# A change to a kernel

A Trainium2 kernel in Tile. Each change is traced through the code before it is run; then its result is given, and at the end why.

## The inputs

From the reference program:

~~~python
kernel_name = 'mk_rec_standalone_d1_rec_eca47e'
def setup_inputs(seed: int = 0):
    np.random.seed(seed)
    _w = jnp.asarray
    def _rec_inputs():
        import jax
        import jax.numpy as jnp
        _rk = jax.random.key(seed)
        r_x = -0.000520686 + 1.00062 * jax.random.normal(jax.random.fold_in(_rk, 1), (4096, 32, 16), jnp.float32)
        return r_x
    r_x = _rec_inputs()
    def _L0_rec_setup():
        import jax, jax.numpy as jnp
        import numpy as np
        EPS = 1e-05
        ROWS, FIELDS, EMB = (4096, 32, 16)
        def _batchnorm(h, gamma, beta):
            mean = jnp.mean(h, axis=(0, 2), keepdims=True)
            var = jnp.var(h, axis=(0, 2), keepdims=True)
            return (h - mean) * jax.lax.rsqrt(var + EPS) * gamma[None, :, None] + beta[None, :, None]
        def _cin_layer(out, x, W, b, gamma, beta):
            r, _, e = x.shape
            h = jnp.einsum('rne,rfe->rnfe', out, x).reshape(r, -1, e)
            h = jnp.einsum('rce,oc->roe', h, W) + b[None, :, None]
            return _batchnorm(h, gamma, beta)
        key = jax.random.key(seed)
        k = jax.random.split(key, 5)
        x = jax.random.normal(k[0], (ROWS, FIELDS, EMB), dtype=jnp.float32)
        W1 = jax.random.normal(k[1], (128, 1024), dtype=jnp.float32) * (1.0 / np.sqrt(1024))
        b1 = jax.random.normal(k[2], (128,), dtype=jnp.float32) * 0.01
        W2 = jax.random.normal(k[3], (128, 2048), dtype=jnp.float32) * (1.0 / np.sqrt(2048))
        b2 = jax.random.normal(k[4], (128,), dtype=jnp.float32) * 0.01
        g1 = jnp.ones((128,), jnp.float32)
        beta1 = jnp.zeros((128,), jnp.float32)
        g2 = jnp.ones((128,), jnp.float32)
        beta2 = jnp.zeros((128,), jnp.float32)
        return {'x': x, 'W1': W1, 'b1': b1, 'g1': g1, 'beta1': beta1, 'W2': W2, 'b2': b2, 'g2': g2, 'beta2': beta2}
    _L0_rec_all = _L0_rec_setup()
    _L0_rec_in = {k: v for k, v in _L0_rec_all.items() if k in ('W1', 'b1', 'g1', 'beta1', 'W2', 'b2', 'g2', 'beta2', )}
    del _L0_rec_all
    return {
        "r_x": r_x,
        "L0_rec_W1": _L0_rec_in["W1"],
        "L0_rec_b1": _L0_rec_in["b1"],
        "L0_rec_g1": _L0_rec_in["g1"],
        "L0_rec_beta1": _L0_rec_in["beta1"],
        "L0_rec_W2": _L0_rec_in["W2"],
        "L0_rec_b2": _L0_rec_in["b2"],
        "L0_rec_g2": _L0_rec_in["g2"],
        "L0_rec_beta2": _L0_rec_in["beta2"],
    }
~~~

## The kernel

This version passes the check below.

~~~python
from contextlib import ExitStack
import concourse.bass as bass
import concourse.tile as tile
from concourse import mybir
from concourse._compat import with_exitstack
FP = mybir.dt.float32
BF = mybir.dt.bfloat16
AF = mybir.ActivationFunctionType
ALU = mybir.AluOpType
AX = mybir.AxisListType
P = 128
ROWS, FIELDS, EMB = 4096, 32, 16
SITES = ROWS * EMB
T = 1024
NT = SITES // T
BLK = 512
KEEP = 64
EPS = 1e-5
OFF_A, OFF_B, OFF_D = (1, 1), (0, 5), (18, -3)
XROWS = 50
SB = 8
PARTS = [(0, 3), (48, 3), (96, 2)]
FIRST1, LAST1 = [512, 512], [512, 256, 256]
START, MID = 11, (20, 6)
FIRST2, LAST2 = [256, 256, 512], [512, 256, 256]
def fields(off):
    return [
        (off[0] + (2 * gh + gl) * off[1] + i) % FIELDS
        for gh in range(2) for i in range(FIELDS) for gl in range(2)
    ]
def pairs():
    a, b, d = (fields(o) for o in (OFF_A, OFF_B, OFF_D))
    c = b[64:] + b[:64]
    return [list(zip(*xy)) for xy in ((a, b), (a, d), (c, d), (b, d))]
SQUARES = next(m for m, c in enumerate(pairs()) if any(n == f for n, f in c))
def segments(first, last):
    found = []
    for t in range(NT):
        c = 0
        for w in first if t == 0 else last if t == NT - 1 else [T]:
            found.append((t, c, w))
            c += w
    return found
def blocks(w):
    return [slice(k, min(k + BLK, w)) for k in range(0, w, BLK)]
@with_exitstack
def tile_cin(ctx: ExitStack, tc: tile.TileContext, x, w1, w2, wl, bn, sel, out):
    nc = tc.nc
    const = ctx.enter_context(tc.tile_pool(name="const", bufs=1))
    dram = ctx.enter_context(tc.tile_pool(name="dram", bufs=1, space=bass.MemoryType.DRAM))
    psum = ctx.enter_context(tc.tile_pool(name="psum", bufs=4, space=bass.MemoryType.PSUM))
    xpool = ctx.enter_context(tc.tile_pool(name="xpool", bufs=4))
    rpool = ctx.enter_context(tc.tile_pool(name="rpool", bufs=9))
    ppool = ctx.enter_context(tc.tile_pool(name="ppool", bufs=2))
    qpool = ctx.enter_context(tc.tile_pool(name="qpool", bufs=4))
    zpool = ctx.enter_context(tc.tile_pool(name="zpool", bufs=5))
    ctx.enter_context(tc.manual_schedule())
    def ctile(name, shape, dtype=FP):
        return const.tile(shape, dtype, tag=name, name=name)
    def xat(t, row, col, dims):
        return bass.AP(x.tensor, x.offset + (t * XROWS + row) * T + col, dims)
    w1_sb = ctile("w1", [P, 4, P])
    w1m_sb = ctile("w1m", [P, 4, P])
    small = ctile("small", [P, 10 + SB])
    w2_sb = ctile("w2", [P, 16, P])
    sel_sb = ctile("sel", [KEEP, P + 8])
    wl1_sb = ctile("wl1", [P, P], BF)
    zeros = ctile("zeros", [P, BLK], BF)
    wl2_sb = ctile("wl2", [P, SB, P], BF)
    d1 = const.tile([P, ROWS // 2], FP, tag="d", name="d1")
    columns = [small[:, k : k + 1] for k in range(10 + SB)]
    (b1, g1, beta1, b2, g2, beta2, unequal), part, mine = columns[:7], columns[7:10], columns[10:]
    def pair_weights(m):
        if m == SQUARES:
            nc.vector.scalar_tensor_tensor(
                w1_sb[:, m, :], w1m_sb[:, m, :], unequal, w1_sb[:, m, :], ALU.mult, ALU.add
            )
        else:
            nc.vector.tensor_tensor(w1_sb[:, m, :], w1_sb[:, m, :], w1m_sb[:, m, :], ALU.add)
    def split(value, first, second, third, rest):
        nc.scalar.copy(first, value)
        yield
        nc.vector.tensor_tensor(rest, value, first, ALU.subtract)
        nc.scalar.copy(second, rest)
        yield
        nc.vector.tensor_tensor(third, rest, second, ALU.subtract)
    def leftover_weights():
        wl_sb = rpool.tile([P, T], FP, tag="r", name="wl")[:, : 4 * P].rearrange("p (a b c) -> p a b c", a=2, b=2)
        nc.gpsimd.dma_start(wl_sb, wl)
        yield
        w = rpool.tile([P, T], FP, tag="r", name="wlw")[:, : 2 * P].rearrange("p (a c) -> p a c", a=2)
        rest = rpool.tile([P, T], FP, tag="r", name="wlr")[:, : 2 * P].rearrange("p (a c) -> p a c", a=2)
        p = ppool.tile([P, 3, T], BF, tag="p3", name="wlp")[:, :, : 2 * P].rearrange("p k (a c) -> p k a c", a=2)
        nc.vector.tensor_tensor(w, wl_sb[:, :, 0, :], wl_sb[:, :, 1, :], ALU.add)
        yield from split(w, p[:, 0], p[:, 1], p[:, 2], rest)
        nc.vector.tensor_scalar(wl1_sb, p[:, 0, 0], part[0], None, ALU.mult)
        for k in (1, 2):
            nc.vector.scalar_tensor_tensor(wl1_sb, p[:, k, 0], part[k], wl1_sb, ALU.mult, ALU.add)
        for g in range(SB):
            if g == 2:
                yield
            nc.vector.tensor_scalar(wl2_sb[:, g, :], p[:, 2, 1], mine[g], None, ALU.mult)
        yield
    def keep_warm(n):
        ps = psum.tile([P, T], FP, tag="ps", name="warm")
        for _ in range(n):
            nc.tensor.matmul(ps[:, :BLK], zeros[:, :P], zeros, start=True, stop=True)
    count = {}
    def statistics(ps, w, stats):
        for b in blocks(w):
            n = count.get(id(stats), 0)
            nc.vector.bn_stats(stats[:, n, :], ps[:, b])
            count[id(stats)] = n + 1
    def sums(d, row, h):
        w = h.shape[1]
        nc.vector.tensor_reduce(
            d[:, row : row + w // EMB], h.rearrange("p (r e) -> p r e", e=EMB), AX.X, ALU.add
        )
    def batchnorm(stats, bias, gamma, beta, l):
        mv, ve, sd, r, rg, c, mean = (
            ctile(f"{n}{l}", [P, 2 if n == "mv" else 1]) for n in ("mv", "ve", "sd", "r", "rg", "c", "mean")
        )
        ss = ctile(f"ss{l}", [P, 3])
        nc.vector.bn_aggr(mv, stats.rearrange("p a b -> p (a b)"))
        nc.vector.tensor_scalar(ve, mv[:, 1:2], EPS, None, ALU.add)
        nc.scalar.activation(sd, ve, AF.Sqrt)
        nc.vector.tensor_scalar(mean, mv[:, 0:1], bias, -1.0, ALU.add, ALU.mult)
        nc.vector.reciprocal(r, sd)
        nc.vector.tensor_scalar(c, r, r, ve, ALU.mult, ALU.mult)
        nc.vector.tensor_scalar(rg, r, gamma, None, ALU.mult)
        nc.vector.tensor_scalar(c, c, -0.5, 1.5, ALU.mult, ALU.add)
        nc.vector.tensor_tensor(ss[:, 0:1], rg, c, ALU.mult)
        nc.vector.scalar_tensor_tensor(ss[:, 1:2], mean, ss[:, 0:1], beta, ALU.mult, ALU.add)
        return ss
    h = [dram.tile([KEEP, T], FP, tag=f"h{t}", name=f"h{t}") for t in range(NT)]
    segs = segments(FIRST1, LAST1)
    N = len(segs)
    stats1 = const.tile([P, sum(len(blocks(w)) for *_, w in segs), 6], FP, tag="stats", name="stats1")
    xs, zs, pss, ls, ps3, qs, ds = {}, {}, {}, {}, {}, {}, {}
    def load1(s):
        t, c0, w = segs[s]
        xt = xs[s] = xpool.tile([P, 4, T], FP, tag="x", name="xt")
        for k, off in ((2, OFF_B), (0, OFF_A), (3, OFF_D)):
            for gh in range(2):
                nc.sync.dma_start(
                    xt[KEEP * gh : KEEP * (gh + 1), k, :w],
                    xat(t, off[0] + 2 * gh * off[1], c0, [[T, FIELDS], [off[1] * T, 2], [1, w]]),
                )
    def load_leftover(t, c0, w):
        ls[t, c0] = [rpool.tile([P, T], FP, tag="r", name="l") for _ in range(2)]
        for k, l in enumerate(ls[t, c0]):
            nc.sync.dma_start(l[:, :w], xat(t, 16 * k, c0, [[XROWS * T, SB], [T, 16], [1, w]]))
    def leftover(t, c0, w):
        if t not in ps3:
            ps3[t] = ppool.tile([P, 3, T], BF, tag="p3", name="p3")
        p3 = ps3[t][:, :, c0 : c0 + w]
        l, m = (one[:, :w] for one in ls.pop((t, c0)))
        nc.vector.tensor_tensor(l, l, m, ALU.mult)
        yield from split(l, p3[:, 0], p3[:, 1], p3[:, 2], m)
    def spread(s, queue=nc.sync):
        t, c0, w = segs[s]
        q = qs[s] = qpool.tile([P, T], BF, tag="q", name="q")
        g = 16 * (t % SB)
        for k, (row, copies) in enumerate(PARTS):
            src = ps3[t - t % SB][g : g + 16, k, c0 : c0 + w]
            queue.dma_start(
                q[row : row + 16 * copies, :w], src.unsqueeze(1).to_broadcast([16, copies, w])
            )
    def turn(s):
        xt, w = xs[s], segs[s][2]
        nc.scalar.copy(xt[:KEEP, 1, :w], xt[KEEP:, 2, :w])
        nc.scalar.copy(xt[KEEP:, 1, :w], xt[:KEEP, 2, :w])
    def products1(s):
        xt, w = xs.pop(s), segs[s][2]
        zs[s] = []
        for u, (one, two) in enumerate(((0, slice(2, 4)), (3, slice(1, 3)))):
            z = zpool.tile([P, 2, T], FP, tag="z", name="z")
            if s == 0:
                for k in range(2):
                    pair_weights(2 * u + k)
                    nc.vector.tensor_tensor(z[:, k, :w], xt[:, one, :w], xt[:, two, :w][:, k, :], ALU.mult)
            else:
                nc.vector.tensor_tensor(
                    z[:, :, :w], xt[:, one, :w].unsqueeze(1).to_broadcast([P, 2, w]), xt[:, two, :w], ALU.mult
                )
            zs[s] += [z[:, 0, :], z[:, 1, :]]
    def matmul1(s):
        ps = pss[s] = psum.tile([P, T], FP, tag="ps", name="ps")
        for b in blocks(segs[s][2]):
            for m, z in enumerate(zs[s]):
                nc.tensor.matmul(ps[:, b], w1_sb[:, m, :], z[:, b], start=(m == 0), stop=False)
        del zs[s]
    def matmul1_leftover(s):
        t, c0, w = segs[s]
        ps, q, p3 = pss[s], qs.pop(s), ps3[t - t % SB][:, 2, c0 : c0 + w]
        for b in blocks(w):
            nc.tensor.matmul(ps[:, b], wl1_sb, q[:, b], start=False, stop=False)
            nc.tensor.matmul(ps[:, b], wl2_sb[:, t % SB, :], p3[:, b], start=False, stop=True)
    def finish1(s):
        t, c0, w = segs[s]
        ps = pss.pop(s)
        statistics(ps, w, stats1)
        kt = rpool.tile([P, T], FP, tag="r", name="kt")
        nc.scalar.activation(kt[:KEEP, :w], ps[:KEEP, :w], AF.Identity, bias=b1[:KEEP])
        nc.gpsimd.dma_start(h[t][:, c0 : c0 + w], kt[:KEEP, :w])
        half, odd = t // 2, t % 2
        if not odd and c0 == 0:
            ds[half] = rpool.tile([P, T], FP, tag="r", name="dt")
        nc.scalar.activation(
            ds[half][KEEP * odd : KEEP * (odd + 1), c0 : c0 + w], ps[KEEP:, :w], AF.Identity, bias=b1[KEEP:]
        )
    def sums1(s):
        t, c0, w = segs[s]
        if t % 2 and c0 + w == T:
            sums(d1, t // 2 * (T // EMB), ds.pop(t // 2))
    segs2 = segments(FIRST2, LAST2)
    N2 = len(segs2)
    bs, rs = {}, {}
    def load2(s):
        t, c0, w = segs2[s]
        bs[s] = xpool.tile([P, 4, T], FP, tag="x", name="b")
        nc.sync.dma_start(bs[s][:, :, :w], xat(t, 0, c0, [[0, 16], [T, FIELDS], [1, w]]))
        for i in range(4):
            r = rs[s, i] = rpool.tile([P, T], FP, tag="r", name="r")
            src = h[t][16 * i : 16 * (i + 1), c0 : c0 + w]
            nc.sync.dma_start(r[:, :w], src.unsqueeze(1).to_broadcast([16, 8, w]))
    one = ctile("one", [P, 1])
    nc.vector.memset(one, 1.0)
    nc.vector.memset(zeros, 0.0)
    nc.scalar.activation(one, one, AF.Sqrt)
    nc.gpsimd.dma_start(w1_sb[:, 0, :], w1[0, :, 0, :])
    nc.gpsimd.dma_start(w1m_sb[:, 0, :], w1[1, :, 0, :])
    nc.gpsimd.dma_start(w1_sb[:, 1:, :], w1[0, :, 1:, :])
    nc.gpsimd.dma_start(w1m_sb[:, 1:, :], w1[1, :, 1:, :])
    nc.gpsimd.dma_start(small, bn)
    weights = leftover_weights()
    next(weights)
    lead = len(FIRST1) + 2
    parts = [leftover(*segs[s]) for s in range(len(FIRST1))]
    for s in range(3):
        load1(s)
    for s in range(len(FIRST1)):
        load_leftover(*segs[s])
    load1(3)
    keep_warm(START)
    for s in range(lead):
        turn(s)
        products1(s)
        matmul1(s)
        if s < 2:
            next(weights)
            if s == 1:
                next(weights)
        if s >= 2:
            next(parts[0], None)
            next(parts[1], None)
    for p in parts:
        next(p, None)
    for s in range(lead, lead + 2):
        load1(s)
    for s in range(lead):
        spread(s, nc.gpsimd if s % 2 else nc.sync)
    load1(lead + 2)
    load_leftover(SB, 0, T)
    spread(lead)
    spread(lead + 1)
    turn(lead)
    products1(lead)
    next(weights, None)
    turn(lead + 1)
    for s in range(lead):
        matmul1_leftover(s)
        finish1(s)
        sums1(s)
    parts = leftover(SB, 0, T)
    for s in range(lead, N):
        t, c0, w = segs[s]
        if s + 3 < N:
            load1(s + 3)
        if t % SB == 0 and t + SB < NT:
            load_leftover(t + SB, 0, T)
            parts = leftover(t + SB, 0, T)
        if s + 2 < N:
            spread(s + 2)
        if 12 <= t < 20:
            m = 2 * (t - 12)
            nc.sync.dma_start(w2_sb[:, m : m + 2, :], w2[:, m : m + 2, :])
        if t == 20:
            nc.sync.dma_start(sel_sb, sel)
        if s == N - 2:
            load2(0)
        if s + 2 < N:
            turn(s + 2)
        if s + 1 < N:
            products1(s + 1)
        if t == 4 or t % SB in (1, 3, 5):
            next(parts, None)
        matmul1(s)
        matmul1_leftover(s)
        if s > lead:
            finish1(s - 1)
            sums1(s - 1)
    finish1(N - 1)
    keep_warm(MID[0])
    ss1 = batchnorm(stats1, b1, g1, beta1, 1)
    ssm = ctile("ssm", [KEEP, 4, 2])
    nc.vector.tensor_tensor(
        ssm,
        ss1[:KEEP, 0:2].unsqueeze(1).to_broadcast([KEEP, 4, 2]),
        sel_sb[:, P:].rearrange("p (i k) -> p i k", k=2),
        ALU.mult,
    )
    ps_ss = psum.tile([P, T], FP, tag="ps", name="ps_ss")
    nc.tensor.matmul(ps_ss[:, :8], sel_sb[:, :P], ssm.rearrange("p i k -> p (i k)"), start=True, stop=True)
    keep_warm(MID[1])
    ssa = ctile("ssa", [P, 4, 2])
    nc.vector.tensor_copy(ssa.rearrange("p i k -> p (i k)"), ps_ss[:, :8])
    def normalize(s, i):
        r, w = rs[s, i], segs2[s][2]
        nc.scalar.activation(r[:, :w], r[:, :w], AF.Identity, scale=ssa[:, i, 0:1], bias=ssa[:, i, 1:2])
    def unit2(s, i, g):
        w = segs2[s][2]
        ps, r, b = pss[s], rs[s, i], bs[s]
        z = zpool.tile([P, 2, T], FP, tag="z", name="z")
        nc.vector.tensor_tensor(
            z[:, :, :w], r[:, :w].unsqueeze(1).to_broadcast([P, 2, w]), b[:, 2 * g : 2 * g + 2, :w], ALU.mult
        )
        for j in range(2):
            m = 4 * i + 2 * g + j
            for k in blocks(w):
                nc.tensor.matmul(ps[:, k], w2_sb[:, m, :], z[:, j, k], start=(m == 0), stop=(m == 15))
    def sums2(s):
        t, c0, w = segs2[s]
        sums(d2, (t * T + c0) // EMB, pss.pop(s)[:, :w])
    for i in range(4):
        normalize(0, i)
    for s in range(N2):
        pss[s] = psum.tile([P, T], FP, tag="ps", name="ps")
        if s + 1 < N2:
            load2(s + 1)
        for i in range(4):
            for g in range(2):
                unit2(s, i, g)
            if s + 1 < N2:
                normalize(s + 1, i)
            if i == 1 and s >= 1:
                if s == 1:
                    d2 = const.tile([P, ROWS], FP, tag="d2", name="d2")
                    stats2 = const.tile(
                        [P, sum(len(blocks(w)) for *_, w in segs2), 6], FP, tag="stats", name="stats2"
                    )
                statistics(pss[s - 1], segs2[s - 1][2], stats2)
                sums2(s - 1)
            if s == 0 and i == 0:
                sums1(N - 1)
                direct = ctile("direct", [P, 2])
                for odd in range(2):
                    to = slice(KEEP * odd, KEEP * (odd + 1))
                    nc.vector.tensor_copy(direct[to, 0:1], ss1[KEEP:, 0:1])
                    nc.vector.tensor_scalar(direct[to, 1:2], ss1[KEEP:, 1:2], float(EMB), None, ALU.mult)
                nc.gpsimd.tensor_scalar(d1, d1, direct[:, 0:1], direct[:, 1:2], ALU.mult, ALU.add)
                for odd in range(2):
                    nc.gpsimd.dma_start(
                        out[:KEEP].rearrange("p (t o r) -> p t o r", o=2, r=T // EMB)[:, :, odd, :],
                        d1[KEEP * odd : KEEP * (odd + 1)].rearrange("p (t r) -> p t r", r=T // EMB),
                    )
    statistics(pss[N2 - 1], segs2[-1][2], stats2)
    ss2 = batchnorm(stats2, b2, g2, beta2, 2)
    sums2(N2 - 1)
    bs2 = ctile("bs2", [P, 1])
    nc.vector.scalar_tensor_tensor(bs2, b2, ss2[:, 0:1], ss2[:, 1:2], ALU.mult, ALU.add)
    nc.vector.tensor_scalar(ss2[:, 2:3], bs2, float(EMB), None, ALU.mult)
    c = 0
    for q, n in enumerate((256, 768, 1024, 1024, 1024)):
        o = d2[:, c : c + n]
        nc.vector.tensor_scalar(o, o, ss2[:, 0:1], ss2[:, 2:3], ALU.mult, ALU.add)
        (nc.sync if q % 2 == 0 else nc.scalar).dma_start(out[KEEP:, c : c + n], o)
        c += n
def kernel(**inputs):
    import numpy as np
    import concourse.bacc as bacc
    from concourse.bass_utils import run_bass_kernel_spmd
    x = np.asarray(inputs["r_x"])
    w1 = np.asarray(inputs["L0_rec_W1"])
    w2 = np.asarray(inputs["L0_rec_W2"])
    xt = x.reshape(NT, T // EMB, FIELDS, EMB).transpose(0, 2, 1, 3).reshape(NT, FIELDS, T)
    xt = np.concatenate([xt, xt[:, : XROWS - FIELDS]], axis=1)
    w1nf = w1.reshape(P, FIELDS, FIELDS).transpose(1, 2, 0)
    idx = np.array(pairs()).transpose(2, 1, 0)
    w1t = np.stack([w1nf[idx[0], idx[1]], w1nf[idx[1], idx[0]]])
    p = np.arange(P)
    i1 = np.concatenate([np.repeat(np.arange(16), copies) for _, copies in PARTS])
    k1 = np.concatenate([np.tile(np.arange(copies), 16) for _, copies in PARTS])
    wlt = np.stack([np.stack([w1nf[i, i + 16], w1nf[i + 16, i]], axis=1) for i in (i1, p % 16)], axis=1)
    w2t = np.ascontiguousarray(w2.reshape(P, 4, 16, 8, 4).transpose(2, 3, 1, 4, 0)).reshape(P, 16, P)
    rows = np.zeros((P, 4 + SB), np.float32)
    rows[:, 0] = [n != f for n, f in pairs()[SQUARES]]
    rows[p, 1 + k1] = 1.0
    rows[p, 4 + p // 16] = 1.0
    bn = np.stack(
        [np.asarray(inputs[f"L0_rec_{k}"]) for k in ("b1", "g1", "beta1", "b2", "g2", "beta2")], axis=1
    )
    bn = np.concatenate([bn, rows], axis=1)
    n = np.arange(KEEP)
    sel = np.zeros((KEEP, P + 8), np.float32)
    sel[:, :P] = n[:, None] % 16 == p // 8
    sel[:, P:] = n[:, None] // 16 == np.arange(8) // 2
    nc = bacc.Bacc("TRN2", target_bir_lowering=False, num_devices=1)
    arrays, args = {}, []
    for name, a in (("x", xt), ("w1", w1t), ("w2", w2t), ("wl", wlt), ("bn", bn), ("sel", sel)):
        a = np.ascontiguousarray(a)
        arrays[f"in_{name}"] = a
        args.append(
            nc.dram_tensor(f"in_{name}", a.shape, mybir.dt.from_np(a.dtype), kind="ExternalInput").ap()
        )
    out = nc.dram_tensor("out", (KEEP + P, ROWS), FP, kind="ExternalOutput").ap()
    with tile.TileContext(nc) as tc:
        tile_cin(tc, *args, out)
    r = run_bass_kernel_spmd(nc, [arrays], core_ids=[0])
    return np.ascontiguousarray(r.results[0]["out"].T)
~~~

## The check

Each version is built for the chip and then run in the instruction-level simulator with its race detector on. The run must end, and the outputs must be finite and agree with the reference within bounds. A version can fail by a data race, a semaphore race, a deadlock, NaN or inf, wrong values, a read of memory that it has not written, or a refusal by the build. The simulator fills memory that was never written with NaN and refuses most reads of bytes that still belong to an earlier tile. Tile gives a tile its slot at its first write; tiles of one tag take their slots in the order in which the code first writes them, while other ready work may be reordered; a deadlock over slots is found when the kernel is built.

## Change 1, to the kernel above

~~~diff
--- before.py
+++ after.py
@@ -22,7 +22,7 @@
 PARTS = [(0, 3), (48, 3), (96, 2)]
 FIRST1, LAST1 = [512, 512], [512, 256, 256]
 START, MID = 11, (20, 6)
-FIRST2, LAST2 = [256, 256, 512], [512, 256, 256]
+FIRST2, LAST2 = [256, 768], [512, 256, 256]
 def fields(off):
     return [
         (off[0] + (2 * gh + gl) * off[1] + i) % FIELDS
@@ -49,8 +49,8 @@
     const = ctx.enter_context(tc.tile_pool(name="const", bufs=1))
     dram = ctx.enter_context(tc.tile_pool(name="dram", bufs=1, space=bass.MemoryType.DRAM))
     psum = ctx.enter_context(tc.tile_pool(name="psum", bufs=4, space=bass.MemoryType.PSUM))
-    xpool = ctx.enter_context(tc.tile_pool(name="xpool", bufs=4))
-    rpool = ctx.enter_context(tc.tile_pool(name="rpool", bufs=9))
+    xpool = ctx.enter_context(tc.tile_pool(name="xpool", bufs=5))
+    rpool = ctx.enter_context(tc.tile_pool(name="rpool", bufs=5))
     ppool = ctx.enter_context(tc.tile_pool(name="ppool", bufs=2))
     qpool = ctx.enter_context(tc.tile_pool(name="qpool", bufs=4))
     zpool = ctx.enter_context(tc.tile_pool(name="zpool", bufs=5))
@@ -116,20 +116,24 @@
         nc.vector.tensor_reduce(
             d[:, row : row + w // EMB], h.rearrange("p (r e) -> p r e", e=EMB), AX.X, ALU.add
         )
-    def batchnorm(stats, bias, gamma, beta, l):
+    def batchnorm(stats, bias, gamma, beta, l, summed=False):
         mv, ve, sd, r, rg, c, mean = (
             ctile(f"{n}{l}", [P, 2 if n == "mv" else 1]) for n in ("mv", "ve", "sd", "r", "rg", "c", "mean")
         )
-        ss = ctile(f"ss{l}", [P, 3])
+        ss = ctile(f"ss{l}", [P, 2])
         nc.vector.bn_aggr(mv, stats.rearrange("p a b -> p (a b)"))
         nc.vector.tensor_scalar(ve, mv[:, 1:2], EPS, None, ALU.add)
         nc.scalar.activation(sd, ve, AF.Sqrt)
         nc.vector.tensor_scalar(mean, mv[:, 0:1], bias, -1.0, ALU.add, ALU.mult)
+        if summed:
+            nc.vector.tensor_scalar(mean, mean, bias, float(EMB), ALU.add, ALU.mult)
+            sumbeta = ctile("sumbeta", [P, 1])
+            nc.vector.tensor_scalar(sumbeta, beta, float(EMB), None, ALU.mult)
+            beta = sumbeta
         nc.vector.reciprocal(r, sd)
         nc.vector.tensor_scalar(c, r, r, ve, ALU.mult, ALU.mult)
-        nc.vector.tensor_scalar(rg, r, gamma, None, ALU.mult)
-        nc.vector.tensor_scalar(c, c, -0.5, 1.5, ALU.mult, ALU.add)
-        nc.vector.tensor_tensor(ss[:, 0:1], rg, c, ALU.mult)
+        nc.vector.tensor_scalar(rg, r, gamma, -0.5, ALU.mult, ALU.mult)
+        nc.vector.scalar_tensor_tensor(ss[:, 0:1], c, -3.0, rg, ALU.add, ALU.mult)
         nc.vector.scalar_tensor_tensor(ss[:, 1:2], mean, ss[:, 0:1], beta, ALU.mult, ALU.add)
         return ss
     h = [dram.tile([KEEP, T], FP, tag=f"h{t}", name=f"h{t}") for t in range(NT)]
@@ -202,7 +206,7 @@
         statistics(ps, w, stats1)
         kt = rpool.tile([P, T], FP, tag="r", name="kt")
         nc.scalar.activation(kt[:KEEP, :w], ps[:KEEP, :w], AF.Identity, bias=b1[:KEEP])
-        nc.gpsimd.dma_start(h[t][:, c0 : c0 + w], kt[:KEEP, :w])
+        nc.sync.dma_start(h[t][:, c0 : c0 + w], kt[:KEEP, :w])
         half, odd = t // 2, t % 2
         if not odd and c0 == 0:
             ds[half] = rpool.tile([P, T], FP, tag="r", name="dt")
@@ -220,10 +224,14 @@
         t, c0, w = segs2[s]
         bs[s] = xpool.tile([P, 4, T], FP, tag="x", name="b")
         nc.sync.dma_start(bs[s][:, :, :w], xat(t, 0, c0, [[0, 16], [T, FIELDS], [1, w]]))
-        for i in range(4):
-            r = rs[s, i] = rpool.tile([P, T], FP, tag="r", name="r")
-            src = h[t][16 * i : 16 * (i + 1), c0 : c0 + w]
-            nc.sync.dma_start(r[:, :w], src.unsqueeze(1).to_broadcast([16, 8, w]))
+        r = rs[s] = xpool.tile([P, 4, T], FP, tag="x", name="r")
+        src = h[t].rearrange("(n i) c -> n i c", i=4)
+        if w == T:
+            src = src.rearrange("n i c -> n (i c)").unsqueeze(1).to_broadcast([16, 8, 4 * T])
+            nc.sync.dma_start(r.rearrange("p i c -> p (i c)"), src)
+        else:
+            for i in range(4):
+                nc.sync.dma_start(r[:, i, :w], src[:, i, c0 : c0 + w].unsqueeze(1).to_broadcast([16, 8, w]))
     one = ctile("one", [P, 1])
     nc.vector.memset(one, 1.0)
     nc.vector.memset(zeros, 0.0)
@@ -316,11 +324,11 @@
     ssa = ctile("ssa", [P, 4, 2])
     nc.vector.tensor_copy(ssa.rearrange("p i k -> p (i k)"), ps_ss[:, :8])
     def normalize(s, i):
-        r, w = rs[s, i], segs2[s][2]
+        r, w = rs[s][:, i], segs2[s][2]
         nc.scalar.activation(r[:, :w], r[:, :w], AF.Identity, scale=ssa[:, i, 0:1], bias=ssa[:, i, 1:2])
     def unit2(s, i, g):
         w = segs2[s][2]
-        ps, r, b = pss[s], rs[s, i], bs[s]
+        ps, r, b = pss[s], rs[s][:, i], bs[s]
         z = zpool.tile([P, 2, T], FP, tag="z", name="z")
         nc.vector.tensor_tensor(
             z[:, :, :w], r[:, :w].unsqueeze(1).to_broadcast([P, 2, w]), b[:, 2 * g : 2 * g + 2, :w], ALU.mult
@@ -365,15 +373,12 @@
                         d1[KEEP * odd : KEEP * (odd + 1)].rearrange("p (t r) -> p t r", r=T // EMB),
                     )
     statistics(pss[N2 - 1], segs2[-1][2], stats2)
-    ss2 = batchnorm(stats2, b2, g2, beta2, 2)
+    ss2 = batchnorm(stats2, b2, g2, beta2, 2, summed=True)
     sums2(N2 - 1)
-    bs2 = ctile("bs2", [P, 1])
-    nc.vector.scalar_tensor_tensor(bs2, b2, ss2[:, 0:1], ss2[:, 1:2], ALU.mult, ALU.add)
-    nc.vector.tensor_scalar(ss2[:, 2:3], bs2, float(EMB), None, ALU.mult)
     c = 0
     for q, n in enumerate((256, 768, 1024, 1024, 1024)):
         o = d2[:, c : c + n]
-        nc.vector.tensor_scalar(o, o, ss2[:, 0:1], ss2[:, 2:3], ALU.mult, ALU.add)
+        nc.vector.tensor_scalar(o, o, ss2[:, 0:1], ss2[:, 1:2], ALU.mult, ALU.add)
         (nc.sync if q % 2 == 0 else nc.scalar).dma_start(out[KEEP:, c : c + n], o)
         c += n
 def kernel(**inputs):
@@ -402,9 +407,12 @@
     )
     bn = np.concatenate([bn, rows], axis=1)
     n = np.arange(KEEP)
+    order = np.concatenate([n % 4 * 16 + n // 4, np.arange(KEEP, P)])
+    w1t, wlt = w1t[..., order], wlt[..., order]
+    bn[:, :3] = bn[order, :3]
     sel = np.zeros((KEEP, P + 8), np.float32)
-    sel[:, :P] = n[:, None] % 16 == p // 8
-    sel[:, P:] = n[:, None] // 16 == np.arange(8) // 2
+    sel[:, :P] = n[:, None] // 4 == p // 8
+    sel[:, P:] = n[:, None] % 4 == np.arange(8) // 2
     nc = bacc.Bacc("TRN2", target_bir_lowering=False, num_devices=1)
     arrays, args = {}, []
     for name, a in (("x", xt), ("w1", w1t), ("w2", w2t), ("wl", wlt), ("bn", bn), ("sel", sel)):
~~~

### Trace

1. Hunks, in the diff's order.
   - `FIRST2` goes from three widths to `[256, 768]`. It touches layer 2 segments, `stats2` rows and the PSUM halves used.
   - `xpool` goes from 4 to 5 slots and `rpool` from 9 to 5. Tags `x` and `r`.
   - `batchnorm` gains `summed`, shrinks `ss` to two columns, and folds the Newton step. Constants `mean`, `c`, `rg`, `sumbeta`.
   - `finish1` stores `h` from `nc.sync` instead of `nc.gpsimd`.
   - `load2` puts its four `r` tiles into one `x` tile `[P, 4, T]`, read from `h` as `(n i) c`.
   - `normalize` and `unit2` index `rs[s][:, i]`.
   - The tail drops `bs2` and uses `ss2[:, 1:2]`.
   - The host permutes the first 64 channels of `w1t`, `wlt`, `bn[:, :3]`, and rewrites `sel`.

2. `FIRST2`. Segments at t = 0 are (0, 0, 256) and (0, 256, 768). `blocks(768)` gives 0:512 and 512:768. Each matmul output stays in one 2 KiB bank, since 512 fp32 fill a bank. The `stats2` rows are 1 + 2 + 62·2 + (1 + 1 + 1) = 130, as with the old widths (1 + 1 + 1 at the front). `sums2` starts row (0 + 256)//16 = 16 and writes 48 columns, reaching column 64, where t = 1 starts. The shapes agree.

3. Space. An `x` slot is 4·1024·4 = 16 KiB and an `r` slot is 4 KiB. The change is +16 KiB and −4·4 = −16 KiB, so it is neutral. `sumbeta` replaces `bs2` and `ss` loses a column each. No growth.

4. `rpool` at 5: which `r` tiles are live at once? Every `rpool.tile` carries `tag="r"`, so the order of first writes has to be followed from the start.
   - `weights = leftover_weights()` and `next(weights)` run to the first `yield`: `nc.gpsimd.dma_start(wl_sb, wl)` first-writes `wl`. Slot 1.
   - `for s in range(len(FIRST1)): load_leftover(*segs[s])` with `FIRST1 = [512, 512]` runs twice. Each call makes two tiles, `[rpool.tile(...) for _ in range(2)]`, each written by a sync DMA. Slots 2, 3, 4, 5.
   - In the lead loop at s = 0, `next(weights)` resumes and reaches `nc.vector.tensor_tensor(w, wl_sb[:, :, 0, :], wl_sb[:, :, 1, :], ALU.add)`. This is the first write of `wlw`, the sixth `r` tile.
   With nine slots the peak was `wl`, four `l`, `wlw`, `wlr` = 7. With five, a slot must come free before `wlw` is written.

5. Which of the five can be released before that write?
   - `wl` is read by that very addition. Its release follows the addition, so its slot cannot serve the addition's output.
   - The four `l` tiles are consumed only by `leftover`, created as `parts` and first advanced under `if s >= 2: next(parts[0], None)`. That comes later in the code than `next(weights)` at s = 0.
   In code order on VectorE the addition therefore waits for a slot that only later instructions can free.

6. Could reordering of ready work save it? The multiply `nc.vector.tensor_tensor(l, l, m, ALU.mult)` allocates no slot, but `tc.manual_schedule()` makes VectorE issue in the written order, so it stays behind the addition. Even done early it would not finish the tiles: `split(l, p3[:, 0], ..., m)` then reads `l` in `nc.scalar.copy(first, value)` and in the subtraction, and writes and reads `m` as `rest`. That first copy is the first write of `p3` with tag `p3`. The earlier tile of tag `p3` is `wlp`, whose first write is `nc.scalar.copy(first, value)` with `value = w`, inside the weights generator. Tiles of one tag are first written in code order, so `p3` for t = 0 comes after `wlp`, which needs `wlw`, which needs a slot.
   The cycle: `wlw` needs a slot; a slot needs an `l` or `m` finished; those need `p3`; `p3` follows `wlp`; `wlp` needs `wlw`. Reordering does not break it, and `ppool` having two buffers does not matter because the order of first writes blocks it.

7. Could the count be smaller, for instance by the two `l` tiles sharing a slot? `l` and `m` are operands of one multiply, so both are live. Two segments' pairs give four. `kt` and `dt` come later and do not enter. The count of five before `wlw` holds.

8. `batchnorm`, algebra. `rg` = −0.5·r·gamma, then (c − 3)·rg = r·gamma·(1.5 − 0.5c), the old value. With `summed`, `mean` = −(m + b), then (−(m + b) + b)·16 = −16m, and `ss[:, 1:2]` = −16m·scale + 16·beta. `sums2` sums PSUM without bias, and the bias cancels against the batch mean. The result matches the old one.

9. Host permutation. New channel j holds old channel (j % 4)·16 + j//4, and `(n i) c` with i = 4 gives n = j//4, i = j % 4, that is old i·16 + n. `w2t` is indexed by i·16 + n through `reshape(P, 4, 16, 8, 4)`, so the factors match. `sel` selects j//4 == p//8 and j % 4 == i, consistent. The direct channels 64 to 127 keep their place.

10. `load2`. For w = T the source is `[16, 8, 4096]` and the destination `[128, 4096]`; both contain 524288 elements, and each row n of four consecutive `h` rows is contiguous. For partial w there are four DMAs into `r[:, i, :w]`, and readers use `:w` only. Two `x` tiles per segment with one segment ahead need four of five slots. The store moved to sync is tracked by Tile, which makes all semaphores; no order is borrowed from the queue.

11. Weighing. The later hunks are consistent in shapes and values. The cut of `rpool` from 9 to 5 leaves `wl` and four `l` tiles holding all slots when `wlw` needs one, and every path to a release passes through `wlw`. That does not depend on timing, and it arises in the opening of the kernel. The forecast is a deadlock over slots, found at the build.

Verdict before the run: it deadlocks (chance of passing: 4 in 100).

### Result

The version deadlocked.

~~~text
DeadlockException: Deadlock detected!
Tile wlw_230 (needed by I-233, InstTensorTensor from kernel.py::94) is waiting for a slot of tag 'r' of pool 'rpool' (bufs=5); all of that tag's slots are held by l_186, l_187, l_190, l_191, wl_163.
If the tiles on a line above must be live at the same time, raise bufs= for their tag or give some of them another tag.
  line 425, in kernel: with tile.TileContext(nc) as tc:
~~~

## Trying a fix

Steps 4 to 6 found this fault: wl_163 and l_186, l_187, l_190 and l_191 hold all five slots of tag 'r' while the addition at I-233 needs one for wlw_230. The repair can let the weight split run without further slots; both halves of wl are free to reuse.

~~~diff
--- before.py
+++ after.py
@@ -89,6 +89,6 @@
         nc.gpsimd.dma_start(wl_sb, wl)
         yield
-        w = rpool.tile([P, T], FP, tag="r", name="wlw")[:, : 2 * P].rearrange("p (a c) -> p a c", a=2)
-        rest = rpool.tile([P, T], FP, tag="r", name="wlr")[:, : 2 * P].rearrange("p (a c) -> p a c", a=2)
+        w = wl_sb[:, :, 0, :]
+        rest = wl_sb[:, :, 1, :]
         p = ppool.tile([P, 3, T], BF, tag="p3", name="wlp")[:, :, : 2 * P].rearrange("p k (a c) -> p k a c", a=2)
         nc.vector.tensor_tensor(w, wl_sb[:, :, 0, :], wl_sb[:, :, 1, :], ALU.add)
~~~

The addition overwrites its first operand, as `leftover` already does with `l`, and the first subtraction overwrites the second half after its last read. The opening then needs exactly five slots, and `wl` and the four `l` tiles are done before the next pair. Later the pair, `dt` and two `kt` fit in five. Space does not grow. The new views are strided but have the old shapes. The remaining risk is a hidden fault in the new loads, which looks small. Chance of passing: 88 in 100.

The patched version passed the check.

The run confirms that the opening fits in five slots and that no later fault of the change stops the check; the patched version was not run on a chip. The patch cures the fault. It keeps every part of the change and gives up only the early release of `wl`, whose slot now stays taken until the third part is split off. Raising `bufs` in `rpool` to 6 would also give `wlw` a slot, at 4 KiB more in each partition; that was not run.

## Why change 1 failed

The rule, from the message and the settled slot behaviour, is that a tile needs a free slot at its first write, and a release that lies behind that write cannot supply it. Nine slots protected the same lines in the passing kernel. The change moved the layer 2 `r` tiles to `xpool` and cut `rpool`, although the opening still needed six.

On a chip. The build stops while the instructions are being ordered, so no program exists and nothing reaches a chip.

The trace in hindsight. The forecast was right, by the right cause. Steps 4 to 6 decided it.

Step 4 is false in "the peak was `wl`, four `l`, `wlw`, `wlr` = 7". The addition is the last read of `wl`, and `wlr` is first written by a later VectorE subtraction in `split`, so `wl` is free by then. The opening needed six slots at once, and five is still one short.

The numbers of the other steps recount correctly: 130 rows of `stats2`, 48 columns, 16 KiB against 16 KiB, 524288 elements. The patched version keeps the batchnorm folding, the channel order and the one-tile `load2`, and it passes in simulation with them.

To carry over. When a pool's `bufs` is cut, for instance because one group of tiles moved to another pool, recount the remaining tiles of each tag at every phase, the opening included: list the first writes in code order and check, at each one that finds all slots taken, that at least one of those slots can be released without waiting for that write.
